# A change to a kernel

A Trainium2 kernel in raw Bass. Each change is traced through the code before it is run; then its result is given, and at the end why.

## The inputs

From the reference program:

~~~python
kernel_name = 'mk_seq_preln_d1_jaxref_r8_ef38d2'
~~~

The reference program's inputs, by name, type and shape:

~~~text
L0_attn_x: float32 [4, 512, 128]
L0_attn_Wq: float32 [128, 1024]
L0_attn_Wk: float32 [128, 1024]
L0_attn_Wv: float32 [128, 1024]
L0_attn_Wr: float32 [1024, 128]
L0_ffn_Wqkv: float32 [6, 128, 3072]
L0_ffn_q_scale: float32 [6, 64]
L0_ffn_k_scale: float32 [6, 64]
L0_ffn_Wo: float32 [6, 1024, 128]
L0_ffn_ln_g: float32 [6, 128]
L0_ffn_ln_b: float32 [6, 128]
L0_ffn_W1: float32 [6, 128, 682]
L0_ffn_b1: float32 [6, 682]
L0_ffn_W2: float32 [6, 341, 128]
L0_ffn_b2: float32 [6, 128]
~~~

## The kernel

This version passes the check below. Parts that the changes do not touch are left out, as marked.

~~~python
from contextlib import ExitStack
import concourse.bass as bass
from concourse import mybir
F32 = mybir.dt.float32
BF16 = mybir.dt.bfloat16
ALU = mybir.AluOpType
ACT = mybir.ActivationFunctionType
AX = mybir.AxisListType
P = 128
E = 128
HEADS = 16
DH = 64
INNER = HEADS * DH
PAIRS = HEADS // 2
BATCH = 4
SEQ = 512
TPB = SEQ // P
TILES = BATCH * TPB
DEPTH = 6
WIN = 32
GRP = 2 * WIN
SPAN = GRP + WIN
HG = 4
# ... lines 24 to 27 left out
PENALTY = -50.0
FORBID = -1e25
SCALE = 0.125
QK_SCALE = 8.0
LN_EPS = 1e-5
NORM2_EPS = 1e-24
UP_FIRST = 2
class Sig:
    def __init__(self, nc, ctx, name, per, owner, lag=1):
        self.sem = ctx.enter_context(nc.semaphore(name))
        self.per, self.owner, self.lag = per, owner, lag
    def at(self, unit, event=None):
        n = self.per - 1 if event is None else event
        return (unit + self.lag) * self.per + n + 1
def build(nc, x, wq, wk, wv, wr, wqkv, qscale, kscale, wo, lng, lnb, w1, b1, w2, b2, rot, out):
    pe, act, dve, pool, sp = nc.tensor, nc.scalar, nc.vector, nc.gpsimd, nc.sync
    with ExitStack() as keep:
        def sb(name, shape, dt=F32, ctx=keep):
            return ctx.enter_context(nc.sbuf_tensor(name, shape, dt))
        bank = [keep.enter_context(nc.psum_tensor(f'bank{i}', [P, 512], F32)) for i in range(8)]
        X = sb('X', [P, TILES, E])
        XM = sb('XM', [P, TILES, E])
        ident = sb('ident', [P, P])
        s_c = keep.enter_context(nc.semaphore('s_const'))
        passed = {}
        def settle(eng):
            k = str(eng.engine)
            if k not in passed:
                passed[k] = keep.enter_context(nc.semaphore(f'passed{len(passed)}'))
            eng.sem_inc(passed[k], 1)
        identb = sb('identb', [P, P], BF16)
        stats = sb('stats', [P, TPB, 6])
        mv = sb('mv', [P, TPB, 2])
        veps = sb('veps', [P, TPB])
        rstd = sb('rstd', [P, TPB])
        mhalf = sb('mhalf', [P, 64])
        def in_dma(engine, sem, dst, src):
            engine.dma_start(dst, src).then_inc(sem, 16)
        x_t = x.rearrange('b (t p) e -> p (b t) e', p=P)
        out_t = out.rearrange('b (t p) e -> p (b t) e', p=P)
        band = sb('band', [P, 2, HG, SPAN], BF16)
        XT = sb('XT', [P, SEQ + 1])
        XT2 = sb('XT2', [P, SEQ + 1])
        VN = [sb(f'VN{i}', [P, INNER]) for i in range(2)]
# ... lines 72 to 456 stand in the diff
            WQKV = sbl('WQKV', [P, 2, 3 * INNER])
            WO = sbl('WO', [P, 2, PAIRS, E])
            W1 = sbl('W1', [P, 2, 2 * FF])
            W2 = sbl('W2', [P, 2, len(FFC), E])
            QKS = sbl('QKS', [P, 2, 2, DH])
            B1 = sbl('B1', [P, 2, 2 * FF])
            B2 = sbl('B2', [P, 2, E])
            ROT = sbl('ROT', [P, 4, TPB, DH])
            RT = sbl('RT', [P, 4, TPB, DH])
# ... lines 466 to 487 left out
            s_i = ctx.enter_context(nc.semaphore('s_i'))
            s_m = ctx.enter_context(nc.semaphore('s_m'))
            s_w = ctx.enter_context(nc.semaphore('s_w'))
# ... lines 491 to 496 left out
            l_x_staged = sig('xs', 1, 'act')
# ... lines 498 to 1205 left out
            def dve_slot(s, t, last=False, with_ffn=True, first=False, after=False):
                ps, pt = (s, t - 1) if t else (s - 1, TPB - 1)
# ... lines 1208 to 1283 left out
            def pool_slot(s, t, last=False, with_ffn=True, first=False, after=False):
                ps, pt = (s, t - 1) if t else (s - 1, TPB - 1)
# ... lines 1286 to 1309 left out
            def dve_ln2(b):
                for t in range(TPB):
                    dve.bn_stats(stats[:, t, :], X[:, b * TPB + t, :]).then_inc(lst.sem, 1)
                dve.wait_ge(lst.sem, lst.at(b, TPB - 1))
                settle(dve)
                for t in range(TPB):
                    i = dve.bn_aggr(mv[:, t, :], stats[:, t, :])
# ... lines 1317 to 1319 left out
                dve.tensor_scalar(veps[:, :], mv[:, :, 1], LN_EPS, None, ALU.add).then_inc(lve.sem, 1)
                dve.wait_ge(lrs.sem, lrs.at(b))
                for t in range(TPB):
                    xt = X[:, b * TPB + t, :]
                    dve.tensor_scalar(xt, xt, mv[:, t, 0:1], rstd[:, t:t + 1], ALU.subtract, ALU.mult).then_inc(lx.sem, 1)
            def pool_ln2(b):
                pool.wait_ge(lve.sem, lve.at(b))
# ... lines 1327 to 1333 stand in the diff
                for c in range(6):
                    pe_front_chunk(0, 0, c)
                for t in range(TPB):
                    pe_slot(0, t, with_ffn=False, first=t == 0)
                with pe.Fori(0, STEPS - 2) as i:
                    for t in range(TPB):
                        pe_slot(1 + i, t)
                for t in range(TPB - 1):
                    pe_slot(STEPS - 1, t)
                pe_slot(STEPS - 1, TPB - 1, last=True)
# ... lines 1344 to 1350 stand in the diff
                act_front_x(0, 0)
                for c in range(6):
                    act_front_chunk(0, 0, c)
# ... lines 1354 to 1358 left out
                with act.Fori(0, STEPS - 2) as i:
# ... lines 1360 to 1366 left out
            def dve_layers_program():
                i = dve.tensor_copy(XM[:, :, :], X[:, :, :])
                i.then_inc(s_m, 1)
# ... lines 1370 to 1376 stand in the diff
                dve_front_x(0, 0)
                for k in range(2):
# ... lines 1379 to 1387 left out
                with dve.Fori(0, STEPS - 2) as i:
# ... lines 1389 to 1394 left out
                dve_ffn_alone(STEPS - 1)
            def pool_layers_program():
# ... lines 1397 to 1403 stand in the diff
                    for c in (2 * k, 2 * k + 1):
                        pool_front_products(0, 0, c)
# ... lines 1406 to 1410 left out
                with pool.Fori(0, STEPS - 2) as i:
# ... lines 1412 to 1418 left out
            def sp_layers_program():
                in_dma(sp, s_i, ROT[:, :, :, :], rot.rearrange('k (t p) d -> p k t d', p=P))
                in_dma(sp, s_i, LGB[0:DEPTH, :], lng)
                in_dma(sp, s_i, LGB[DEPTH:2 * DEPTH, :], lnb)
# ... lines 1423 to 1429 stand in the diff
                            sp_place_v(first + i, t)
                with sp.Fori(0, DEPTH - 1) as l:
                    for t in range(TPB + 1):
                        sp_place_v(l * BATCH + t // TPB, t % TPB)
                    sp.wait_ge(f_x_done.sem, f_x_done.at(l * BATCH - 1))
                    sp.wait_ge(l_cos_table.sem, l_cos_table.at(l * BATCH))
                    sp.wait_ge(s_w, (l + 1) * 16 * NW)
                    load_layer(sp, bass.ds(l + 1, 1), (l + 1) % 2, s_w)
                    for t in range(1, TPB):
                        sp_place_v(l * BATCH + 1, t)
                    steps_v(l * BATCH + 2, BATCH - 2)
                steps_v((DEPTH - 1) * BATCH, BATCH)
                sp.wait_ge(s_w, DEPTH * 16 * NW)
                sp.wait_ge(s_i, 48)
                for t in (TPB - 2, TPB - 1):
                    v_placed(sp, STEPS - 1, t)
            with nc.Block() as block:
                @block.tensor
                def _(pe_queue):
                    for s in [x for x in sigs if x.owner == 'pe']:
                        pe.sem_inc(s.sem, s.lag * s.per)
                    pe_layers_program()
                @block.scalar
                def _(act_queue):
                    for s in [x for x in sigs if x.owner == 'act']:
                        act.sem_inc(s.sem, s.lag * s.per)
                    act_layers_program()
                @block.vector
                def _(dve_queue):
                    for s in [x for x in sigs if x.owner == 'dve']:
                        dve.sem_inc(s.sem, s.lag * s.per)
                    dve_layers_program()
                @block.gpsimd
                def _(pool_queue):
                    for s in [x for x in sigs if x.owner == 'pool']:
                        pool.sem_inc(s.sem, s.lag * s.per)
                    pool_layers_program()
                @block.sync
                def _(sp_queue):
                    for s in [x for x in sigs if x.owner == 'sp']:
                        sp.sem_inc(s.sem, s.lag * s.per)
                    sp_layers_program()
        with ExitStack() as ctx:
            s_o = ctx.enter_context(nc.semaphore('s_o'))
            s_d = ctx.enter_context(nc.semaphore('s_d'))
            def dve_out_program():
                for b in range(BATCH):
                    r = slice(b * TPB, (b + 1) * TPB)
                    dve.tensor_tensor(XM[:, r, :], XM[:, r, :], X[:, r, :], ALU.add).then_inc(s_o, 1)
            def sp_out_program():
                for b in range(BATCH):
                    r = slice(b * TPB, (b + 1) * TPB)
                    sp.wait_ge(s_o, b + 1)
                    sp.dma_start(out_t[:, r, :], XM[:, r, :]).then_inc(s_d, 16)
                sp.wait_ge(s_d, 16 * BATCH)
            with nc.Block() as block:
                @block.tensor
                def _(pe_queue):
                    pass
                @block.scalar
                def _(act_queue):
                    pass
                @block.vector
                def _(dve_queue):
                    dve_out_program()
                @block.gpsimd
                def _(pool_queue):
                    pass
                @block.sync
                def _(sp_queue):
                    sp_out_program()
# ... lines 1501 to 1503 left out
def rotary_constants():
# ... lines 1505 to 1511 left out
    base = ((half + f(0.4 * DH)) / f(1.4 * DH)).astype(f)
    power = ((pos - SEQ // 2) / f(WIN // 2)).astype(f)
    scale = np.power(base[None, :].astype(np.float64), power[:, None])
    scale = np.concatenate([scale, scale], -1)
    sign = np.where(np.arange(DH) < DH // 2, -1.0, 1.0)
# ... lines 1517 to 1534 left out
~~~

## The check

Each version is built for the chip and then run in the instruction-level simulator with its race detector on. The run must end, and the outputs must be finite and agree with the reference within bounds. A version can fail by a data race, a semaphore race, a deadlock, NaN or inf, wrong values, a read of memory that it has not written, or a refusal by the build. The simulator fills memory that was never written with NaN and refuses most reads of bytes that still belong to an earlier tile.

## Change 1, to the kernel above

~~~diff
--- before.py
+++ after.py
@@ -72,385 +72,334 @@
         none = sb('none', [WIN, INNER])
         KZL = sb('KZL', [P, PAIRS, 2, WIN + SEQ])
         s_k = keep.enter_context(nc.semaphore('s_k'))
-        def clear_and_mask(eng):
-            eng.memset(KZL[:, :, :, :], 0.0).then_inc(s_k, 1)
-            eng.memset(XT[:, :], 0.0).then_inc(s_k, 1)
-            eng.memset(XT2[:, :], 0.0).then_inc(s_k, 1)
-            eng.memset(band[:, :, :, :], 0.0).then_inc(s_k, 1)
-            eng.memset(none[:, :], 0.0).then_inc(s_k, 1)
-            eng.memset(VN[1][:, :], 0.0).then_inc(s_k, 1)
-            eng.wait_ge(s_k, 6)
-            n = 6
-            for grp in range(2):
-                rows = slice(grp * GRP, (grp + 1) * GRP)
-                bm = band[rows, :, :, :].rearrange('p k h j -> p (k h) j')
-                for base, sign in ((0, 1), (WIN, -1)):
-                    eng.affine_select(out=bm, in_=bm, compare_op=ALU.is_ge, fill=FORBID, base=base, pattern=[[0, 2 * HG], [sign, SPAN]], channel_multiplier=-sign).then_inc(s_k, 1)
-                    n += 1
-                    eng.wait_ge(s_k, n)
-            eng.memset(band[0:GRP, 0, :, 0:WIN], FORBID).then_inc(s_k, 1)
+        UNITS = BATCH * PAIRS
+        STEPS1 = UNITS * TPB
+        AHEAD = 3
+        FAR = 3.0e38
+        def since(n):
+            return max(n, 0)
         with ExitStack() as ctx:
             def sbl(name, shape, dt=F32):
                 return sb(name, shape, dt, ctx)
+            def event(name):
+                return ctx.enter_context(nc.semaphore(name))
             W0 = sbl('W0', [P, 3, INNER])
             WR = sbl('WR', [P, PAIRS, E])
             XNT = sbl('XNT', [P, BATCH * SEQ])
             XN0 = sbl('XN0', [P, TPB, E])
-            WP = [sbl(f'WP{i}', [P, 3, P]) for i in range(2)]
-            XNS = [sbl(f'XNS{i}', [P, SEQ]) for i in range(2)]
             QT = [sbl(f'QT{i}', [P, SEQ]) for i in range(2)]
-            KZ = [sbl(f'KZ{i}', [P, 2, SEQ]) for i in range(2)]
-            V = [sbl(f'V{i}', [P, TPB, P]) for i in range(2)]
-            PR = [sbl(f'PR{i}', [P, SEQ]) for i in range(2)]
+            KT = [sbl(f'KT{i}', [P, SEQ]) for i in range(2)]
+            V = [sbl(f'V{i}', [P, TPB, P]) for i in range(3)]
+            PR = [[sbl(f'PR{i}{e}', [P, SEQ]) for e in range(2)] for i in range(4)]
             PTS = [[sbl(f'PTS{i}{e}', [P, TPB, SEQ]) for e in range(2)] for i in range(2)]
             OT = sbl('OT', [P, SEQ])
-            NM = sbl('NM', [P, 8])
-            RS = sbl('RS', [P, 8])
-            RI = sbl('RI', [P, 8])
-            causal = sbl('causal', [P, SEQ], BF16)
-            s_in = ctx.enter_context(nc.semaphore('s_x'))
-            s_w0 = ctx.enter_context(nc.semaphore('s_w0'))
-            ln_stats_done = Sig(nc, ctx, 'lnst', 5, 'dve')
-            ln_var_done = Sig(nc, ctx, 'lnve', 1, 'dve')
-            ln_rstd_done = Sig(nc, ctx, 'lnrs', 1, 'pool')
-            ln_scaled = Sig(nc, ctx, 'lnxn', 4, 'dve')
-            ln_turned = Sig(nc, ctx, 'lntr', 1, 'pe')
-            ln_kept = Sig(nc, ctx, 'lnev', 1, 'act')
-            def pe_ln_program():
-                with pe.Fori(0, BATCH) as b:
-                    pe.wait_ge(s_c, 9)
-                    pe.wait_ge(ln_scaled.sem, ln_scaled.at(b))
-                    pe.wait_ge(ln_kept.sem, ln_kept.at(b - 1))
-                    for t in range(TPB):
-                        i = pe.transpose(bank[7][:, t * P:(t + 1) * P], XN0[:, t, :], ident[:, :])
-                    i.then_inc(ln_turned.sem, 1)
-            def act_ln_program():
-                with act.Fori(0, BATCH) as b:
-                    act.wait_ge(ln_turned.sem, ln_turned.at(b))
-                    act.activation(XNT[:, bass.ds(b * SEQ, SEQ)], bank[7][:, :], ACT.Copy).then_inc(ln_kept.sem, 1)
-            def dve_ln_program():
-                with dve.Fori(0, BATCH) as b:
-                    dve.wait_ge(s_in, 32)
-                    for t in range(TPB):
-                        dve.bn_stats(stats[:, t, :], X[:, b * TPB + t, :]).then_inc(ln_stats_done.sem, 1)
-                    for t in range(TPB):
-                        dve.wait_ge(ln_stats_done.sem, ln_stats_done.at(b, t))
-                        settle(dve)
-                        i = dve.bn_aggr(mv[:, t, :], stats[:, t, :])
-                    i.then_inc(ln_stats_done.sem, 1)
-                    dve.wait_ge(ln_stats_done.sem, ln_stats_done.at(b))
-                    dve.wait_ge(ln_rstd_done.sem, ln_rstd_done.at(b - 1))
-                    dve.tensor_scalar(veps[:, :], mv[:, :, 1], LN_EPS, None, ALU.add).then_inc(ln_var_done.sem, 1)
-                    dve.wait_ge(ln_rstd_done.sem, ln_rstd_done.at(b))
-                    dve.wait_ge(ln_turned.sem, ln_turned.at(b - 1))
-                    for t in range(TPB):
-                        dve.tensor_scalar(XN0[:, t, :], X[:, b * TPB + t, :], mv[:, t, 0:1], rstd[:, t:t + 1], ALU.subtract, ALU.mult).then_inc(ln_scaled.sem, 1)
-            def pool_ln_program():
+            NM = sbl('NM', [P, 4, 2])
+            RS = sbl('RS', [P, 4, 2])
+            RI = sbl('RI', [P, 4, 2])
+            causal = sbl('causal', [P, SEQ + 3 * P])
+            s_x = [event(f's_x{b}') for b in range(BATCH)]
+            s_wqkv = [event(f's_w{i}') for i in range(3)]
+            s_wr = event('s_wr')
+            s_own = event('ln_stats')
+            s_var = event('ln_var')
+            s_rstd = event('ln_rstd')
+            s_xn = event('ln_scaled')
+            s_xt = event('ln_turned')
+            s_xnt = event('ln_kept')
+            s_q = event('q_done')
+            s_kd = event('k_done')
+            s_v = event('v_done')
+            s_qkept = event('q_kept')
+            s_kkept = event('k_kept')
+            s_vkept = event('v_kept')
+            s_s = event('scores_done')
+            s_max = event('max_done')
+            s_exp = event('exp_done')
+            s_recip = event('recip_done')
+            s_norm = event('probs_normed')
+            s_turn = event('probs_turned')
+            s_pt = [event(f'probs_kept{e}') for e in range(2)]
+            s_av = event('values_done')
+            s_okept = event('values_kept')
+            s_y = event('out_done')
+            s_res = event('residual_added')
+            def pe_ln_turn(b):
+                pe.wait_ge(s_xn, TPB * (b + 1))
+                if b:
+                    pe.wait_ge(s_vkept, PAIRS * (b - 1) + 7)
+                else:
+                    pe.wait_ge(s_c, 7)
+                for t in range(TPB):
+                    i = pe.transpose(bank[7][:, t * P:(t + 1) * P], XN0[:, t, :], ident[:, :])
+                i.then_inc(s_xt, 1)
+            def pe_project_q(u):
+                b, p = divmod(u, PAIRS)
+                if p == 0:
+                    pe.wait_ge(s_xnt, b + 1)
+                if u == 0:
+                    pe.wait_ge(s_wqkv[0], 16)
+                pe.wait_ge(s_okept, since(u - 2))
+                pe.matmul(bank[6][:, :], W0[:, 0, p * P:(p + 1) * P], XNT[:, b * SEQ:(b + 1) * SEQ], start=True, stop=True).then_inc(s_q, 1)
+            def pe_project_k(u):
+                b, p = divmod(u, PAIRS)
+                if u == 0:
+                    pe.wait_ge(s_wqkv[1], 16)
+                pe.wait_ge(s_res, since(u - 2))
+                pe.matmul(bank[7][:, :], W0[:, 1, p * P:(p + 1) * P], XNT[:, b * SEQ:(b + 1) * SEQ], start=True, stop=True).then_inc(s_kd, 1)
+            def pe_project_v(u):
+                b, p = divmod(u, PAIRS)
+                if u == 0:
+                    pe.wait_ge(s_wqkv[2], 16)
+                pe.wait_ge(s_kkept, u + 1)
+                for t in range(TPB):
+                    i = pe.matmul(bank[7][:, t * P:(t + 1) * P], XNT[:, b * SEQ + t * P:b * SEQ + (t + 1) * P], W0[:, 2, p * P:(p + 1) * P], start=True, stop=True)
+                i.then_inc(s_v, 1)
+            def pe_scores(g):
+                u, j = divmod(g, TPB)
+                if j == 0:
+                    pe.wait_ge(s_qkept, u + 1)
+                    pe.wait_ge(s_kkept, u + 1)
+                pe.wait_ge(s_max, since(2 * g - 2))
+                for e in range(2):
+                    h = slice(e * DH, (e + 1) * DH)
+                    pe.matmul(bank[2 * (g % 2) + e][:, :], QT[u % 2][h, j * P:(j + 1) * P], KT[u % 2][h, :], start=True, stop=True).then_inc(s_s, 1)
+            def pe_turn(g):
+                for e in range(2):
+                    pe.wait_ge(s_norm, 2 * g + e + 1)
+                    pe.wait_ge(s_pt[e], g)
+                    for k in range(TPB):
+                        i = pe.transpose(bank[4 + e][:, k * P:(k + 1) * P], PR[g % 4][e][:, k * P:(k + 1) * P], ident[:, :])
+                    i.then_inc(s_turn, 1)
+            def pe_values(u, k):
+                if k == 0:
+                    pe.wait_ge(s_vkept, u + 1)
+                    pe.wait_ge(s_pt[0], TPB * (u + 1))
+                    pe.wait_ge(s_pt[1], TPB * (u + 1))
+                    pe.wait_ge(s_qkept, min(u + 3, UNITS))
+                for e in range(2):
+                    i = pe.matmul(bank[6][e * DH:(e + 1) * DH, :], V[u % 3][:, k, e * DH:(e + 1) * DH], PTS[u % 2][e][:, k, :], start=k == 0, stop=k == TPB - 1)
+                if k == TPB - 1:
+                    i.then_inc(s_av, 1)
+            def pe_project_out(u):
+                if u == 0:
+                    pe.wait_ge(s_wr, 16)
+                pe.wait_ge(s_okept, u + 1)
+                pe.wait_ge(s_vkept, min(u + 3, UNITS))
+                if u % PAIRS == 4 and u < UNITS - PAIRS:
+                    pe.wait_ge(s_xnt, u // PAIRS + 2)
+                for t in range(TPB):
+                    i = pe.matmul(bank[7][:, t * P:(t + 1) * P], OT[:, t * P:(t + 1) * P], WR[:, u % PAIRS, :], start=True, stop=True)
+                i.then_inc(s_y, 1)
+            def pe_dense_program():
+                pe_ln_turn(0)
+                for g in range(-5, STEPS1 + TPB):
+                    u, j = divmod(g, TPB)
+                    if 0 <= g + AHEAD < STEPS1:
+                        pe_scores(g + AHEAD)
+                    if 0 <= g < STEPS1:
+                        pe_turn(g)
+                    if j == 0:
+                        if u + 1 < UNITS:
+                            pe_project_k(u + 1)
+                        if u >= 1:
+                            pe_values(u - 1, 0)
+                    if j == 1:
+                        if u + 1 < UNITS:
+                            pe_project_v(u + 1)
+                        if u >= 1:
+                            pe_values(u - 1, 1)
+                    if j == 2:
+                        if u >= 1:
+                            pe_values(u - 1, 2)
+                            pe_values(u - 1, 3)
+                        if 0 <= u < UNITS - PAIRS and u % PAIRS == 5:
+                            pe_ln_turn(u // PAIRS + 1)
+                    if j == 3:
+                        if u >= 1:
+                            pe_project_out(u - 1)
+                        if u + 2 < UNITS:
+                            pe_project_q(u + 2)
+            def act_ln_keep(b):
+                act.wait_ge(s_xt, b + 1)
+                act.activation(XNT[:, b * SEQ:(b + 1) * SEQ], bank[7][:, :], ACT.Copy).then_inc(s_xnt, 1)
+            def act_keep_q(u):
+                act.wait_ge(s_q, u + 1)
+                act.wait_ge(s_s, since(8 * (u - 1)))
+                act.activation(QT[u % 2][:, :], bank[6][:, :], ACT.Copy).then_inc(s_qkept, 1)
+            def act_keep_v(u):
+                act.wait_ge(s_v, u + 1)
+                act.wait_ge(s_av, since(u - 2))
+                act.activation(V[u % 3][:, :, :], bank[7][:, :].rearrange('p (t d) -> p t d', t=TPB), ACT.Copy).then_inc(s_vkept, 1)
+            def act_keep_values(u):
+                act.wait_ge(s_av, u + 1)
+                act.wait_ge(s_y, u)
+                act.activation(OT[:, :], bank[6][:, :], ACT.Copy).then_inc(s_okept, 1)
+            def act_keep_probs(g):
+                u, j = divmod(g, TPB)
+                act.wait_ge(s_turn, 2 * g + 2)
+                act.wait_ge(s_av, since(u - 1))
+                act.activation(PTS[u % 2][1][:, :, j * P:(j + 1) * P], bank[5][:, :].rearrange('p (k q) -> p k q', k=TPB), ACT.Copy).then_inc(s_pt[1], 1)
+            def act_exp(g, e):
+                act.wait_ge(s_max, 2 * g + e + 1)
+                act.activation(PR[g % 4][e][:, :], PR[g % 4][e][:, :], ACT.Exp, bias=NM[:, g % 4, e:e + 1], scale=-1.0, accum_out=RS[:, g % 4, e:e + 1]).then_inc(s_exp, 1)
+            def act_dense_program():
+                act_ln_keep(0)
+                for g in range(-5, STEPS1 + TPB):
+                    u, j = divmod(g, TPB)
+                    if j == 0 and u + 1 < UNITS:
+                        act_keep_q(u + 1)
+                    if j == 2 and u + 1 < UNITS:
+                        act_keep_v(u + 1)
+                    if j == 3:
+                        if u >= 1:
+                            act_keep_values(u - 1)
+                        if 0 <= u < UNITS - PAIRS and u % PAIRS == 5:
+                            act_ln_keep(u // PAIRS + 1)
+                    if 0 <= g < STEPS1:
+                        act_keep_probs(g)
+                    if 0 <= g + AHEAD < STEPS1:
+                        act_exp(g + AHEAD, 0)
+                        act_exp(g + AHEAD, 1)
+            def dve_ln_stats(b):
+                dve.wait_ge(s_x[b], 16)
+                for t in range(TPB):
+                    dve.bn_stats(stats[:, t, :], X[:, b * TPB + t, :]).then_inc(s_own, 1)
+            def dve_ln_var(b):
+                dve.wait_ge(s_own, 5 * b + 4)
+                for t in range(TPB):
+                    i = dve.bn_aggr(mv[:, t, :], stats[:, t, :])
+                i.then_inc(s_own, 1)
+                dve.wait_ge(s_own, 5 * b + 5)
+                dve.tensor_scalar(veps[:, :], mv[:, :, 1], LN_EPS, None, ALU.add).then_inc(s_var, 1)
+            def dve_ln_scale(b, t):
+                dve.wait_ge(s_rstd, b + 1)
+                dve.wait_ge(s_xt, b)
+                dve.tensor_scalar(XN0[:, t, :], X[:, b * TPB + t, :], mv[:, t, 0:1], rstd[:, t:t + 1], ALU.subtract, ALU.mult).then_inc(s_xn, 1)
+            def dve_keep_k(u):
+                dve.wait_ge(s_kd, u + 1)
+                dve.wait_ge(s_s, since(8 * (u - 1)))
+                dve.tensor_scalar(KT[u % 2][:, :], bank[7][:, :], SCALE, None, ALU.mult).then_inc(s_kkept, 1)
+            def dve_mask_max(g, e):
+                j = g % TPB
+                if g == 0 and e == 0:
+                    dve.wait_ge(s_c, 7)
+                dve.wait_ge(s_s, 2 * g + e + 1)
+                dve.wait_ge(s_turn, since(2 * (g - 4) + e + 1))
+                dve.tensor_tensor_reduce(out=PR[g % 4][e][:, :], in0=bank[2 * (g % 2) + e][:, :], in1=causal[:, 3 * P - j * P:3 * P - j * P + SEQ], scale=-1.0, scalar=FAR, op0=ALU.add, op1=ALU.min, accum_out=NM[:, g % 4, e:e + 1]).then_inc(s_max, 1)
+            def dve_reciprocal(g):
+                dve.wait_ge(s_exp, 2 * g + 2)
+                dve.wait_ge(s_norm, since(2 * (g - 4) + 2))
+                dve.reciprocal(RI[:, g % 4, :], RS[:, g % 4, :]).then_inc(s_recip, 1)
+            def dve_keep_probs(g):
+                u, j = divmod(g, TPB)
+                dve.wait_ge(s_turn, 2 * g + 1)
+                dve.wait_ge(s_av, since(u - 1))
+                dve.tensor_copy(PTS[u % 2][0][:, :, j * P:(j + 1) * P], bank[4][:, :].rearrange('p (k q) -> p k q', k=TPB)).then_inc(s_pt[0], 1)
+            def dve_residual(u):
+                b = u // PAIRS
+                dve.wait_ge(s_y, u + 1)
+                dve.wait_ge(s_res, u)
+                xb = X[:, b * TPB:(b + 1) * TPB, :]
+                dve.tensor_tensor(xb, xb, bank[7][:, :].rearrange('p (t e) -> p t e', t=TPB), ALU.add).then_inc(s_res, 1)
+            def dve_dense_program():
+                dve_ln_stats(0)
+                dve_ln_var(0)
+                for t in range(TPB):
+                    dve_ln_scale(0, t)
+                for g in range(-5, STEPS1 + TPB + 1):
+                    u, j = divmod(g, TPB)
+                    if j == 0 and u >= 2:
+                        dve_residual(u - 2)
+                    if 0 <= g + AHEAD < STEPS1:
+                        dve_mask_max(g + AHEAD, 0)
+                    if 0 <= g + AHEAD - 1 < STEPS1:
+                        dve_reciprocal(g + AHEAD - 1)
+                    if 0 <= g + AHEAD < STEPS1:
+                        dve_mask_max(g + AHEAD, 1)
+                    if 0 <= g < STEPS1:
+                        dve_keep_probs(g)
+                    if j == 0 and u + 1 < UNITS:
+                        dve_keep_k(u + 1)
+                    if 0 <= u < UNITS - PAIRS:
+                        b, p = divmod(u, PAIRS)
+                        if p == 1 and j == 1:
+                            dve_ln_stats(b + 1)
+                        if p == 1 and j == 3:
+                            dve_ln_var(b + 1)
+                        if p in (3, 4) and j in (1, 3):
+                            dve_ln_scale(b + 1, 2 * (p - 3) + j // 2)
+            def pool_constants():
                 pool.memset(ident[:, :], 0.0).then_inc(s_c, 1)
                 pool.memset(identb[:, :], 0.0).then_inc(s_c, 1)
                 pool.memset(causal[:, :], 0.0).then_inc(s_c, 1)
                 pool.memset(mhalf[:, :], -0.5).then_inc(s_c, 1)
-                for i in range(2):
-                    pool.memset(KZ[i][:, :, :], 0.0).then_inc(s_c, 1)
-                pool.wait_ge(s_c, 6)
+                pool.wait_ge(s_c, 4)
                 for m in (ident, identb):
                     pool.affine_select(out=m[:, :], in_=m[:, :], compare_op=ALU.not_equal, fill=1.0, base=0, pattern=[[-1, P]], channel_multiplier=1).then_inc(s_c, 1)
-                pool.affine_select(out=causal[:, :], in_=causal[:, :], compare_op=ALU.is_ge, fill=PENALTY, base=0, pattern=[[-1, SEQ]], channel_multiplier=1).then_inc(s_c, 1)
-                with pool.Fori(0, BATCH) as b:
-                    pool.wait_ge(s_c, 9)
-                    pool.wait_ge(ln_var_done.sem, ln_var_done.at(b))
-                    pool.tensor_tensor(rstd[:, :], veps[:, :], mhalf[:, 0:TPB], ALU.pow).then_inc(ln_rstd_done.sem, 1)
-            def sp_ln_program():
-                for i in range(2):
-                    in_dma(sp, s_in, X[:, 8 * i:8 * i + 8, :], x_t[:, 8 * i:8 * i + 8, :])
+                pool.affine_select(out=causal[:, :], in_=causal[:, :], compare_op=ALU.is_ge, fill=PENALTY, base=3 * P, pattern=[[-1, SEQ + 3 * P]], channel_multiplier=1).then_inc(s_c, 1)
+            def pool_ln_rstd(b):
+                pool.wait_ge(s_var, b + 1)
+                pool.tensor_tensor(rstd[:, :], veps[:, :], mhalf[:, 0:TPB], ALU.pow).then_inc(s_rstd, 1)
+            def pool_normalise(g, e):
+                pool.wait_ge(s_recip, g + 1)
+                pool.tensor_scalar(PR[g % 4][e][:, :], PR[g % 4][e][:, :], RI[:, g % 4, e:e + 1], 1.0, ALU.mult, ALU.mult).then_inc(s_norm, 1)
+            def pool_clear(i):
+                if i < PAIRS:
+                    pool.memset(KZL[:, i, :, :], 0.0).then_inc(s_k, 1)
+                if i == PAIRS:
+                    pool.memset(XT[:, :], 0.0).then_inc(s_k, 1)
+                    pool.memset(XT2[:, :], 0.0).then_inc(s_k, 1)
+                if i == PAIRS + 1:
+                    pool.memset(band[:, :, :, :], 0.0).then_inc(s_k, 1)
+                if i == PAIRS + 2:
+                    pool.memset(none[:, :], 0.0).then_inc(s_k, 1)
+                if i == PAIRS + 3:
+                    pool.memset(VN[1][:, :], 0.0).then_inc(s_k, 1)
+                if i >= PAIRS + 4 and i < PAIRS + 8:
+                    grp, m = divmod(i - PAIRS - 4, 2)
+                    base, sign = ((0, 1), (WIN, -1))[m]
+                    bm = band[grp * GRP:(grp + 1) * GRP, :, :, :].rearrange('p k h j -> p (k h) j')
+                    pool.wait_ge(s_k, i + 1)
+                    pool.affine_select(out=bm, in_=bm, compare_op=ALU.is_ge, fill=FORBID, base=base, pattern=[[0, 2 * HG], [sign, SPAN]], channel_multiplier=-sign).then_inc(s_k, 1)
+                if i == PAIRS + 8:
+                    pool.wait_ge(s_k, i + 1)
+                    pool.memset(band[0:GRP, 0, :, 0:WIN], FORBID).then_inc(s_k, 1)
+            def pool_dense_program():
+                pool_constants()
+                pool_ln_rstd(0)
+                for g in range(-2, STEPS1):
+                    u, j = divmod(g, TPB)
+                    if 0 <= g + AHEAD - 1 < STEPS1:
+                        pool_normalise(g + AHEAD - 1, 0)
+                        pool_normalise(g + AHEAD - 1, 1)
+                    if 0 <= u < UNITS - PAIRS and u % PAIRS == 2 and j == 0:
+                        pool_ln_rstd(u // PAIRS + 1)
+                    if g >= 16:
+                        pool_clear((g - 16) // 2 if g % 2 == 0 else 99)
+            def sp_dense_program():
+                in_dma(sp, s_x[0], X[:, 0:TPB, :], x_t[:, 0:TPB, :])
                 for i, w in enumerate((wq, wk, wv)):
-                    in_dma(sp, s_w0, W0[:, i, :], w)
-                in_dma(sp, s_w0, WR[:, :, :], wr.rearrange('(c p) e -> p c e', p=P))
-                sp.wait_ge(s_w0, 64)
+                    in_dma(sp, s_wqkv[i], W0[:, i, :], w)
+                in_dma(sp, s_x[1], X[:, TPB:2 * TPB, :], x_t[:, TPB:2 * TPB, :])
+                in_dma(sp, s_wr, WR[:, :, :], wr.rearrange('(c p) e -> p c e', p=P))
+                for b in range(2, BATCH):
+                    in_dma(sp, s_x[b], X[:, b * TPB:(b + 1) * TPB, :], x_t[:, b * TPB:(b + 1) * TPB, :])
             with nc.Block() as block:
                 @block.tensor
                 def _(pe_queue):
-                    for s in [x for x in (ln_stats_done, ln_var_done, ln_rstd_done, ln_scaled, ln_turned, ln_kept) if x.owner == 'pe']:
-                        pe.sem_inc(s.sem, s.lag * s.per)
-                    pe_ln_program()
+                    pe_dense_program()
                 @block.scalar
                 def _(act_queue):
-                    for s in [x for x in (ln_stats_done, ln_var_done, ln_rstd_done, ln_scaled, ln_turned, ln_kept) if x.owner == 'act']:
-                        act.sem_inc(s.sem, s.lag * s.per)
-                    act_ln_program()
+                    act_dense_program()
                 @block.vector
                 def _(dve_queue):
-                    for s in [x for x in (ln_stats_done, ln_var_done, ln_rstd_done, ln_scaled, ln_turned, ln_kept) if x.owner == 'dve']:
-                        dve.sem_inc(s.sem, s.lag * s.per)
-                    dve_ln_program()
+                    dve_dense_program()
                 @block.gpsimd
                 def _(pool_queue):
-                    for s in [x for x in (ln_stats_done, ln_var_done, ln_rstd_done, ln_scaled, ln_turned, ln_kept) if x.owner == 'pool']:
-                        pool.sem_inc(s.sem, s.lag * s.per)
-                    pool_ln_program()
+                    pool_dense_program()
                 @block.sync
                 def _(sp_queue):
-                    for s in [x for x in (ln_stats_done, ln_var_done, ln_rstd_done, ln_scaled, ln_turned, ln_kept) if x.owner == 'sp']:
-                        sp.sem_inc(s.sem, s.lag * s.per)
-                    sp_ln_program()
-            NJ = 2 * TPB
-            pair_staged = Sig(nc, ctx, 'wps', 2, 'pool')
-            pair_projected = Sig(nc, ctx, 'pj', 3, 'pe')
-            pair_out_act = Sig(nc, ctx, 'pja', 3, 'act')
-            pair_out_dve = Sig(nc, ctx, 'pjd', 1, 'dve')
-            score_done = Sig(nc, ctx, 'sc', NJ, 'pe', 2)
-            max_done = Sig(nc, ctx, 'nm', NJ, 'dve')
-            exp_done = Sig(nc, ctx, 'ex', NJ, 'act')
-            recip_done = Sig(nc, ctx, 'ri', NJ, 'dve')
-            probs_normed = Sig(nc, ctx, 'pn', NJ, 'dve')
-            probs_turned = Sig(nc, ctx, 'pt', NJ, 'pe')
-            probs_kept = [Sig(nc, ctx, f'ptc{e}', TPB, own) for e, own in enumerate(('dve', 'act'))]
-            values_done = Sig(nc, ctx, 'av', 1, 'pe', 2)
-            values_out = Sig(nc, ctx, 'ov', 1, 'act')
-            projected_out = Sig(nc, ctx, 'yy', 1, 'pe')
-            residual_added = Sig(nc, ctx, 'xa', 1, 'dve')
-            sigs0 = (pair_staged, pair_projected, pair_out_act, pair_out_dve, score_done, max_done, exp_done, recip_done, probs_normed, probs_turned, *probs_kept, values_done, values_out, projected_out, residual_added)
-            def pool_stage(u, par):
-                pool.wait_ge(pair_projected.sem, pair_projected.at(u - 1))
-                w = pool.tensor_copy(WP[par][:, :, :], W0[:, :, bass.ds(u % PAIRS * P, P)])
-                w.then_inc(pair_staged.sem, 1)
-                pool.tensor_copy(XNS[par][:, :], XNT[:, bass.ds(u // PAIRS * SEQ, SEQ)]).then_inc(pair_staged.sem, 1)
-            def pe_project(u, par, c):
-                pb = bank[c % 2]
-                pe.wait_ge(pair_staged.sem, pair_staged.at(u))
-                if c == 0:
-                    pe.wait_ge(pair_out_act.sem, pair_out_act.at(u - 1, 2))
-                    pe.matmul(pb[:, :], WP[par][:, 0, :], XNS[par][:, :], start=True, stop=True).then_inc(pair_projected.sem, 1)
-                if c == 1:
-                    pe.wait_ge(pair_out_act.sem, pair_out_act.at(u - 1, 1))
-                    pe.wait_ge(pair_out_dve.sem, pair_out_dve.at(u - 1))
-                    pe.matmul(pb[:, :], WP[par][:, 1, :], XNS[par][:, :], start=True, stop=True).then_inc(pair_projected.sem, 1)
-                if c == 2:
-                    pe.wait_ge(pair_out_act.sem, pair_out_act.at(u, 0))
-                    for t in range(TPB):
-                        i = pe.matmul(pb[:, t * P:(t + 1) * P], XNS[par][:, t * P:(t + 1) * P], WP[par][:, 2, :], start=True, stop=True)
-                    i.then_inc(pair_projected.sem, 1)
-            def act_project(u, par, c):
-                pb = bank[c % 2]
-                act.wait_ge(pair_projected.sem, pair_projected.at(u, c))
-                if c == 0:
-                    act.wait_ge(score_done.sem, score_done.at(u - 2))
-                    act.activation(QT[par][:, :], pb[:, :], ACT.Copy).then_inc(pair_out_act.sem, 1)
-                if c == 1:
-                    act.activation(KZ[par][DH:P, 1, :], pb[DH:P, :], ACT.Copy, scale=SCALE).then_inc(pair_out_act.sem, 1)
-                if c == 2:
-                    act.wait_ge(values_done.sem, values_done.at(u - 2))
-                    act.activation(V[par][:, :, :], pb[:, :].rearrange('p (t d) -> p t d', t=TPB), ACT.Copy).then_inc(pair_out_act.sem, 1)
-            def dve_project(u, par, c):
-                pb = bank[c % 2]
-                if c == 1:
-                    dve.wait_ge(pair_projected.sem, pair_projected.at(u, 1))
-                    dve.wait_ge(score_done.sem, score_done.at(u - 2))
-                    dve.tensor_scalar(KZ[par][0:DH, 0, :], pb[0:DH, :], SCALE, None, ALU.mult).then_inc(pair_out_dve.sem, 1)
-            def pe_scores(u, par, j):
-                qt, e = divmod(j, 2)
-                sbk = bank[2 + j % 2]
-                pe.wait_ge(pair_out_act.sem, pair_out_act.at(u, 1))
-                pe.wait_ge(pair_out_dve.sem, pair_out_dve.at(u))
-                if j >= 2:
-                    pe.wait_ge(exp_done.sem, exp_done.at(u, j - 2))
-                else:
-                    pe.wait_ge(exp_done.sem, exp_done.at(u - 1, NJ - 2 + j))
-                pe.matmul(sbk[:, :], QT[par][:, qt * P:(qt + 1) * P], KZ[par][:, e, :], start=True, stop=False, skip_group_check=True)
-                pe.matmul(sbk[:, qt * P:SEQ], identb[:, :], causal[:, 0:SEQ - qt * P], start=False, stop=True, skip_group_check=True).then_inc(score_done.sem, 1)
-            def act_softmax(u, par, j):
-                sbk = bank[2 + j % 2]
-                act.wait_ge(max_done.sem, max_done.at(u, j))
-                act.wait_ge(recip_done.sem, recip_done.at(u - 1, j))
-                if j >= 2:
-                    act.wait_ge(probs_turned.sem, probs_turned.at(u, j - 2))
-                else:
-                    act.wait_ge(probs_turned.sem, probs_turned.at(u - 1, NJ - 2 + j))
-                act.activation(PR[j % 2][:, :], sbk[:, :], ACT.Exp, bias=NM[:, j:j + 1], accum_out=RS[:, j:j + 1]).then_inc(exp_done.sem, 1)
-            def dve_softmax(u, par, j):
-                sbk = bank[2 + j % 2]
-                dve.wait_ge(score_done.sem, score_done.at(u, j))
-                dve.wait_ge(exp_done.sem, exp_done.at(u - 1, j))
-                dve.tensor_reduce(NM[:, j:j + 1], sbk[:, :], AX.X, ALU.max, negate=True).then_inc(max_done.sem, 1)
-            def dve_normalise(u, par, j):
-                dve.wait_ge(exp_done.sem, exp_done.at(u, j))
-                dve.wait_ge(probs_normed.sem, probs_normed.at(u - 1, j))
-                dve.reciprocal(RI[:, j:j + 1], RS[:, j:j + 1]).then_inc(recip_done.sem, 1)
-                dve.wait_ge(recip_done.sem, recip_done.at(u, j))
-                dve.tensor_scalar(PR[j % 2][:, :], PR[j % 2][:, :], RI[:, j:j + 1], None, ALU.mult).then_inc(probs_normed.sem, 1)
-            def pe_transpose_p(u, par, j):
-                qt, e = divmod(j, 2)
-                tb = bank[4 + j % 2]
-                pe.wait_ge(probs_normed.sem, probs_normed.at(u, j))
-                if qt:
-                    pe.wait_ge(probs_kept[e].sem, probs_kept[e].at(u, qt - 1))
-                else:
-                    pe.wait_ge(probs_kept[e].sem, probs_kept[e].at(u - 1))
-                for k in range(TPB):
-                    i = pe.transpose(tb[:, k * P:(k + 1) * P], PR[j % 2][:, k * P:(k + 1) * P], ident[:, :])
-                i.then_inc(probs_turned.sem, 1)
-            def act_transpose_p(u, par, j):
-                qt, e = divmod(j, 2)
-                tb = bank[4 + j % 2]
-                if e == 1:
-                    act.wait_ge(probs_turned.sem, probs_turned.at(u, j))
-                    act.wait_ge(values_done.sem, values_done.at(u - 2))
-                    dst = PTS[par][e][:, :, qt * P:(qt + 1) * P]
-                    src = tb[:, :].rearrange('p (k q) -> p k q', k=TPB)
-                    (act.tensor_copy(dst, src) if e == 0 else act.activation(dst, src, ACT.Copy)).then_inc(probs_kept[e].sem, 1)
-            def dve_transpose_p(u, par, j):
-                qt, e = divmod(j, 2)
-                tb = bank[4 + j % 2]
-                if e == 0:
-                    dve.wait_ge(probs_turned.sem, probs_turned.at(u, j))
-                    dve.wait_ge(values_done.sem, values_done.at(u - 2))
-                    dst = PTS[par][e][:, :, qt * P:(qt + 1) * P]
-                    src = tb[:, :].rearrange('p (k q) -> p k q', k=TPB)
-                    (dve.tensor_copy(dst, src) if e == 0 else dve.activation(dst, src, ACT.Copy)).then_inc(probs_kept[e].sem, 1)
-            def pe_times_v(u, par, k):
-                if k == 0:
-                    pe.wait_ge(pair_out_act.sem, pair_out_act.at(u, 2))
-                    for e in range(2):
-                        pe.wait_ge(probs_kept[e].sem, probs_kept[e].at(u))
-                    pe.wait_ge(values_out.sem, values_out.at(u - 1))
-                for e in range(2):
-                    i = pe.matmul(bank[6][e * DH:(e + 1) * DH, :], V[par][:, k, e * DH:(e + 1) * DH], PTS[par][e][:, k, :], start=k == 0, stop=k == TPB - 1)
-                if k == TPB - 1:
-                    i.then_inc(values_done.sem, 1)
-            def act_times_v(u, par, k):
-                if k == TPB - 1:
-                    act.wait_ge(values_done.sem, values_done.at(u))
-                    act.wait_ge(projected_out.sem, projected_out.at(u - 1))
-                    act.activation(OT[:, :], bank[6][:, :], ACT.Copy).then_inc(values_out.sem, 1)
-            def pe_project_out(u, par):
-                pe.wait_ge(values_out.sem, values_out.at(u))
-                pe.wait_ge(residual_added.sem, residual_added.at(u - 1))
-                for t in range(TPB):
-                    i = pe.matmul(bank[7][:, t * P:(t + 1) * P], OT[:, t * P:(t + 1) * P], WR[:, u % PAIRS, :], start=True, stop=True)
-                i.then_inc(projected_out.sem, 1)
-            def dve_project_out(u, par):
-                dve.wait_ge(projected_out.sem, projected_out.at(u))
-                dve.wait_ge(residual_added.sem, residual_added.at(u - 1))
-                l_x_staged = X[:, bass.ds(u // PAIRS * TPB, TPB), :]
-                dve.tensor_tensor(l_x_staged, l_x_staged, bank[7][:, :].rearrange('p (t e) -> p t e', t=TPB), ALU.add).then_inc(residual_added.sem, 1)
-            def pe_head(u, par, j):
-                pe_scores(u, par, j)
-            def act_head(u, par, j):
-                act_softmax(u, par, j)
-            def dve_head(u, par, j):
-                dve_softmax(u, par, j)
-            def pe_pair(u, par, prev=True, nxt=True):
-                for j in range(NJ):
-                    ahead = (u, par, j + 2) if j + 2 < NJ else (u + 1, 1 - par, j + 2 - NJ)
-                    if nxt or j + 2 < NJ:
-                        pe_head(*ahead)
-                    pe_transpose_p(u, par, j)
-                    if prev and j < TPB:
-                        pe_times_v(u - 1, 1 - par, j)
-                    if nxt and j in (3, 4, 5):
-                        pe_project(u + 1, 1 - par, j - 3)
-                    if prev and j == 6:
-                        pe_project_out(u - 1, 1 - par)
-            def act_pair(u, par, prev=True, nxt=True):
-                for j in range(NJ):
-                    ahead = (u, par, j + 2) if j + 2 < NJ else (u + 1, 1 - par, j + 2 - NJ)
-                    if nxt or j + 2 < NJ:
-                        act_head(*ahead)
-                    act_transpose_p(u, par, j)
-                    if prev and j < TPB:
-                        act_times_v(u - 1, 1 - par, j)
-                    if nxt and j in (3, 4, 5):
-                        act_project(u + 1, 1 - par, j - 3)
-            def dve_pair(u, par, prev=True, nxt=True):
-                for j in range(NJ):
-                    ahead = (u, par, j + 2) if j + 2 < NJ else (u + 1, 1 - par, j + 2 - NJ)
-                    if nxt or j + 2 < NJ:
-                        dve_head(*ahead)
-                    dve_transpose_p(u, par, j)
-                    if nxt or j + 2 < NJ:
-                        dve_normalise(*ahead)
-                    if nxt and j in (3, 4, 5):
-                        dve_project(u + 1, 1 - par, j - 3)
-                    if prev and j == 6:
-                        dve_project_out(u - 1, 1 - par)
-            def pool_pair(u, par, prev=True, nxt=True):
-                if nxt:
-                    pool_stage(u + 1, 1 - par)
-            def pe_attn_program():
-                for c in range(3):
-                    pe_project(0, 0, c)
-                for j in range(2):
-                    pe_head(0, 0, j)
-                last = BATCH * PAIRS - 1
-                pe_pair(0, 0, prev=False)
-                with pe.Fori(0, last // 2) as v:
-                    for i in (1, 2):
-                        pe_pair(2 * v + i, i % 2)
-                pe_pair(last, last % 2, nxt=False)
-                for k in range(TPB):
-                    pe_times_v(last, last % 2, k)
-                pe_project_out(last, last % 2)
-            def act_attn_program():
-                for c in range(3):
-                    act_project(0, 0, c)
-                for j in range(2):
-                    act_head(0, 0, j)
-                last = BATCH * PAIRS - 1
-                act_pair(0, 0, prev=False)
-                with act.Fori(0, last // 2) as v:
-                    for i in (1, 2):
-                        act_pair(2 * v + i, i % 2)
-                act_pair(last, last % 2, nxt=False)
-                for k in range(TPB):
-                    act_times_v(last, last % 2, k)
-            def dve_attn_program():
-                for c in range(3):
-                    dve_project(0, 0, c)
-                for j in range(2):
-                    dve_head(0, 0, j)
-                    dve_normalise(0, 0, j)
-                last = BATCH * PAIRS - 1
-                dve_pair(0, 0, prev=False)
-                with dve.Fori(0, last // 2) as v:
-                    for i in (1, 2):
-                        dve_pair(2 * v + i, i % 2)
-                dve_pair(last, last % 2, nxt=False)
-                dve_project_out(last, last % 2)
-            def pool_attn_program():
-                pool_stage(0, 0)
-                clear_and_mask(pool)
-                last = BATCH * PAIRS - 1
-                pool_pair(0, 0, prev=False)
-                with pool.Fori(0, last // 2) as v:
-                    for i in (1, 2):
-                        pool_pair(2 * v + i, i % 2)
-                pool_pair(last, last % 2, nxt=False)
-            with nc.Block() as block:
-                @block.tensor
-                def _(pe_queue):
-                    for s in [x for x in sigs0 if x.owner == 'pe']:
-                        pe.sem_inc(s.sem, s.lag * s.per)
-                    pe_attn_program()
-                @block.scalar
-                def _(act_queue):
-                    for s in [x for x in sigs0 if x.owner == 'act']:
-                        act.sem_inc(s.sem, s.lag * s.per)
-                    act_attn_program()
-                @block.vector
-                def _(dve_queue):
-                    for s in [x for x in sigs0 if x.owner == 'dve']:
-                        dve.sem_inc(s.sem, s.lag * s.per)
-                    dve_attn_program()
-                @block.gpsimd
-                def _(pool_queue):
-                    for s in [x for x in sigs0 if x.owner == 'pool']:
-                        pool.sem_inc(s.sem, s.lag * s.per)
-                    pool_attn_program()
-                @block.sync
-                def _(sp_queue):
-                    for s in [x for x in sigs0 if x.owner == 'sp']:
-                        sp.sem_inc(s.sem, s.lag * s.per)
-                    pass
+                    sp_dense_program()
         with ExitStack() as ctx:
             def sbl(name, shape, dt=F32):
                 return sb(name, shape, dt, ctx)
@@ -1327,7 +1276,7 @@
                 pool.wait_ge(lx.sem, lx.at(b - 1))
                 pool.tensor_tensor(rstd[:, :], veps[:, :], mhalf[:, 0:TPB], ALU.pow).then_inc(lrs.sem, 1)
             def pe_layers_program():
-                pe.wait_ge(s_k, 11)
+                pe.wait_ge(s_k, 18)
                 pe.wait_ge(s_i, 48)
                 pe_ln_gains()
                 pe_front_x(0, 0)
@@ -1344,7 +1293,7 @@
                 pe_slot(STEPS, 0, after=True)
                 pe_ffn_alone(STEPS - 1)
             def act_layers_program():
-                act.wait_ge(s_k, 11)
+                act.wait_ge(s_k, 18)
                 act.wait_ge(s_i, 48)
                 act_ln_gains()
                 act_stage_x(0, 0)
@@ -1370,7 +1319,7 @@
                 dve.wait_ge(s_m, 1)
                 with dve.Fori(0, BATCH) as b:
                     dve_ln2(b)
-                dve.wait_ge(s_k, 11)
+                dve.wait_ge(s_k, 18)
                 dve.wait_ge(s_i, 48)
                 dve_ln_gains()
                 dve_rotary_tables(0)
@@ -1397,7 +1346,7 @@
                 with pool.Fori(0, BATCH) as b:
                     pool_ln2(b)
                 pool.wait_ge(lx.sem, lx.at(BATCH - 1))
-                pool.wait_ge(s_k, 11)
+                pool.wait_ge(s_k, 18)
                 pool.wait_ge(s_i, 48)
                 pool_rotary_tables(0)
                 for k in range(2):
@@ -1423,7 +1372,7 @@
                 for i in range(2):
                     sp.sem_inc(s_v[i], 48)
                 load_layer(sp, 0, 0, s_w)
-                sp.wait_ge(s_k, 11)
+                sp.wait_ge(s_k, 18)
                 def steps_v(first, n):
                     with sp.Fori(0, n) as i:
                         for t in range(TPB):
~~~

### Trace

1. The diff, hunk by hunk.
 - Constants: `clear_and_mask` goes. `UNITS`=32, `STEPS1`=128, `AHEAD`=3 and `FAR` arrive.
 - Buffers of the first stage: WP, XNS and KZ go. KT, three V, eight PR, wide `causal` [128, 896] fp32 and 4-slot NM, RS, RI come.
 - Its code: the LN block and the looped attention block become one unrolled block. Banks 0-3 hold scores, 4-5 turned probabilities, 6 Q and values, 7 LN, K, V and the output projection. Plain counters replace the `Sig` objects.
 - Pool constants (`s_c`) and clears (`s_k`) move into that block.
 - The five later hunks raise `s_k` waits from 11 to 18.

2. Does `s_c` reach 7, and `s_k` 18? The four memsets and three selects give 7. `pool_clear` runs i=0..16 at g=16, 18, ..., 48. The KZL pieces give 8, XT and XT2 make 10, then band 11, none 12, VN 13. Four selects wait for 13, 14, 15 and 16, bringing 17; the final memset waits for 17 and brings 18. Odd g passes 99, which does nothing. Both counts close.

3. Is the mask right? A column c keeps zero when 384 + p - c >= 0. The slice for j begins at 384-128j, so key k is kept when p+128j >= k. That is causal; j=0 ends at 896, the buffer's end. On the evident reading, `scale=-1.0` and `op1=ALU.min` leave minus scores in PR and minus the maximum in NM. `act_exp` with scale -1 then gives exp(score - max). The instruction reads one PSUM tensor and one SBUF tensor, within the Trainium skill's PSUM limit of one PSUM tensor input per VectorE instruction. Its exact argument semantics are not printed, so no fault is drawn from it.

4. Score and softmax reuse. `pe_scores(g)` waits `s_max` >= 2g-2, covering both reads of step g-2 in the same banks. `dve_mask_max(g,e)` waits for the turn of g-4, which follows normalise, reciprocal and exp, so PR, NM and RS are free. `dve_reciprocal` waits `s_norm` for g-4 before RI. Score matmuls of e=0 and e=1 use different row tiles but different banks. This closes.

5. SBUF buffers. KT and QT wait `8*(u-1)` scores, all of units 0..u-2. V[u%3] waits `s_av` u-2, PTS u-1, OT `s_y` u. XN0 waits `s_xt` b. Each DMA input has its own semaphore, with X by batch. `veps` is published through `s_var` and `rstd` through `s_rstd`. `bn_aggr` waits `5*b + 4` and the add waits `5*b + 5`. All close.

6. Bank 6. `pe_project_q(u+2)` waits `s_okept` >= u, so values u-1 are out. `pe_values(u-1,0)` waits `s_qkept` u+2, so Q(u+1) is out. At start Q(1), at g=-1, comes after scores(0), which waited `s_qkept` 1. Q(2), at g=3, comes after scores(4) at g=1, which waited 2. Closes.

7. Bank 7, middle trip u=10. At g=40 K(11) waits `s_res` 9, so residual 8 has read the bank. At g=41 V(11) waits `s_kkept` 12. At g=43 `pe_project_out(9)` waits `s_vkept` 12. In LN trips `pe_ln_turn` waits `s_vkept` 8(b-1)+7, and the output projection waits the matching `s_xnt`. The cycle K, V, LN, output is closed here.

8. Bank 7, first trips. -5 gives (-2,3): Q(0), after `s_xnt` 1. g=-4: K(0). g=-3: scores(0), then V(0), which writes bank 7. ACT reads V(0) at j=2 of u=-1, so g=-2. At g=0 PE issues `pe_project_k(1)`, again into bank 7. Its only wait is `pe.wait_ge(s_res, since(u - 2))`, which is 0. No output projection stands between, so `s_vkept` is not waited there. Does another wait imply that `act_keep_v(0)` finished?

9. PE waits up to g=0: scores(0) needs `s_qkept` 1 and `s_kkept` 1; scores(2) needs `s_max` 2; scores(3) needs `s_max` 4; `pe_turn(0)` needs `s_norm` 1 and 2 and `s_pt` 0.
 - `s_norm` 2 follows `s_recip` 1, which follows `s_exp` 2, which is exp(0,1) in ACT's iteration g=-3. That precedes `act_keep_v(0)` in iteration g=-2.
 - `s_max` 4 comes from DVE after reciprocal(0), which again needs only `s_exp` 2.
 - The other waits name nothing later on ACT.
 So no chain leads from ACT's read of bank 7 (V(0)) to PE's write of K(1). ACT is FIFO, but the last ACT event PE depends on is earlier than the read. K(1) writes the same 128 partitions and 512 columns: the race stands, even if usual timing leaves a gap. Were the write to land first, V[0] would be wrong as well.

10. Does it repeat? K(2) at g=4 follows V(1), kept at ACT g=2. `pe_turn(4)` waits `s_pt[1]` >= 4, from ACT's step 3, after that keep. That trip closes.

11. Last trips, where no K is issued. `pe_project_out(30)` at g=127 follows residual 29 through `s_pt[0]` >= 127, since DVE performs residual 29 at g=124. `pe_project_out(31)` at g=131 waits `s_okept` 32 and `s_vkept` 32. Residual 30 runs on DVE at g=128, after `dve_keep_probs(127)`, the last DVE event PE requires (`s_pt[0]` 128). ACT's `act_keep_values(31)` waits only PE's `s_av` and `s_y`. No wait for `s_res` 31 precedes the write to bank 7, so DVE's read of bank 7 and PE's write are unordered: a second instance.

12. Could the run hang before either? PE step g needs turn inputs from Pool step g-2, DVE step g-2 and ACT step g-3. K(u+1) is issued before DVE's `dve_keep_k` waits for it, and V waits for that. LN statistics (p=1), rstd (p=2), scaling (p=3,4) and turn (p=5) run in order. Every producer is reachable, and in this block each semaphore is raised by one engine's compute instructions or by a single DMA, so neither a deadlock nor a semaphore race appears. SBUF cannot be totalled from the printed lines, but WP, XNS and KZ leave as PR grows.

13. Ranking: the g=0 overwrite of V(0) in bank 7 by K(1) comes first, and the g=131 overwrite of output 30 comes last. Both lack ordering on every schedule, whether or not the accesses overlap in time. The Trainium skill's PSUM page says the hardware does not arbitrate such sharing of a bank. The forecast is a data race reported on bank 7.

Verdict before the run: it fails with a data race (chance of passing: 8 in 100).

### Result

The version failed with a data race.

~~~text
PsumBankConflict: PSUM bank conflict (core 0): PE WRITE(bank7) and the earlier Activation READ(bank7) both use PSUM bank 7, partitions 0-31, and nothing orders them: the earlier instruction is Activation instruction #5 and engine PE is only synchronized with Activation instructions through #4.
Prior Instruction I-2948 : ACT Activation wait:S[values_done]>=0 out=[dt.float32@V0_set:[[512, 128], [1, 512]]] in=[dt.float32@bank7_set:[[512, 128], [1, 512]], 0, 1, 0] func=ActivationFunctionType.Copy  update:S[v_kept]++1
Current Instruction I-100 :  PE Matmult wait:S[residual_added]>=0 out=[dt.float32@bank7_set:[[512, 128], [1, 512]]] in=[dt.float32@XNT_set:[[2048, 128], [1, 512]], dt.float32@W0_set+1152:[[3072, 128], [1, 128]]] start_tensor_calc=True stop_tensor_calc=True tile_size=(128, 128) tile_position=(0, 0)  update:S[k_done]++1
~~~

## Trying a fix

Steps 8 and 9 found it: Activation #5 is V(0)'s keep, PE's matmul is K(1), waiting only `residual_added` >= 0, and #4 is exp(0,1). `pe_project_k` needs the preceding V kept. Step 11's final projection needs the preceding residual; `pe_project_out` supplies that.

~~~diff
--- before.py
+++ after.py
@@ -146,4 +146,5 @@
                     pe.wait_ge(s_wqkv[1], 16)
                 pe.wait_ge(s_res, since(u - 2))
+                pe.wait_ge(s_vkept, u)
                 pe.matmul(bank[7][:, :], W0[:, 1, p * P:(p + 1) * P], XNT[:, b * SEQ:(b + 1) * SEQ], start=True, stop=True).then_inc(s_kd, 1)
             def pe_project_v(u):
@@ -186,4 +187,5 @@
                 pe.wait_ge(s_okept, u + 1)
                 pe.wait_ge(s_vkept, min(u + 3, UNITS))
+                pe.wait_ge(s_res, u)
                 if u % PAIRS == 4 and u < UNITS - PAIRS:
                     pe.wait_ge(s_xnt, u // PAIRS + 2)
~~~

K(u) now follows the read of V(u-1), and output u follows residual u-1, so both bank 7 overwrites are ordered. Neither wait closes a cycle: ACT keeps V(0) at g=-2 after PE issues it at g=-3, and DVE adds residual 30 at g=128 before output 31 at g=131. Each counter has one incrementing engine. What remains is a later fault hidden by the first, in the reduction's semantics or in left-out `s_c` or `s_k` waits. Chance of passing: 83 in 100.

The patched version failed with a data race.

~~~text
RaceCondition: Serialization hazard (Pool instruction with Q7 core 4 reading SBUF partitions 64-79 then Pool instruction with Q7 core 0 reading SBUF partitions 64-79): the earlier instruction is Pool instruction #124 and engine Pool is only synchronized with Pool instructions through #120 when the current instruction issues; two Q7 cores both reading, or both writing, the same 16 SBUF partitions at the same time can corrupt data and hang the Pool engine (seen on trn2 hardware). Make the Pool engine wait for the earlier instruction's completion before it issues the current one.
Earlier instruction:
[cut]
~~~

### A second try, on top of the first

The bank 7 conflict of K(1) is gone; a fault it hid shows, before output 31 is reached. Pool #124 and the current instruction read partitions 64-79 through cores 4 and 0; the instruction texts are cut. Cores count from the operand's start partition, so the current one likely is `pool_clear(14)`'s select on `band[64:128]`, issued at g=44. The change put it after `pool_normalise(46, 1)`, whose core 4 reads 64-79. Its `s_k` >= 15 covers only select 13; four normalises of g=43 and g=44 follow that, matching #120 against #124. A repair needs completed normalises before each such select, and a completed select before the next full-width instruction. Select 15 at g=46 has both gaps. After g's normalises, `s_norm` counts 2*(g+3), or 38+4*i.

~~~diff
--- before.py
+++ after.py
@@ -363,5 +363,7 @@
                     bm = band[grp * GRP:(grp + 1) * GRP, :, :, :].rearrange('p k h j -> p (k h) j')
                     pool.wait_ge(s_k, i + 1)
+                    pool.wait_ge(s_norm, 2 * (16 + 2 * i + AHEAD))
                     pool.affine_select(out=bm, in_=bm, compare_op=ALU.is_ge, fill=FORBID, base=base, pattern=[[0, 2 * HG], [sign, SPAN]], channel_multiplier=-sign).then_inc(s_k, 1)
+                    pool.wait_ge(s_k, i + 2)
                 if i == PAIRS + 8:
                     pool.wait_ge(s_k, i + 1)
~~~

At i=14 the wait is `s_norm` >= 94, exactly the normalises issued through g=44; afterwards `s_k` >= 16 is that select's own increment. Both waits name earlier Pool work, so Pool cannot hang on them, and the total of 18 stays. Selects 12 and 13 gain the same harmless waits; the last memset starts at partition 0. A further fault may still be hidden: output 31's ordering, the reduction's values, or left-out lines of the later stage. Chance of passing: 80 in 100.

The patched version passed the check.

The pass bears out both causes, though the patched version was not run on a chip. It cures the faults and adds order that is not needed: selects 12 and 13 start at partition 0 and need neither the `s_norm` wait nor the wait after them. What it gives up without need is overlap of Pool's cores around those two. No run tested `pe.wait_ge(s_res, u)` alone. The second try took the reported select to be 14, and the gap from #120 to #124 fits that: select 13, then the four normalises of g=43 and g=44. The added waits cover select 15 as well.

## Why change 1 failed

Two rules decide the case. A PSUM bank access must be ordered against another engine's access to the same 32-partition quadrant of that bank. Before the change, `pe_project` waited for the ACT read of V, `pair_out_act.at(u - 1, 2)`, and bank 7 was used in the attention block for the output projection alone, behind `residual_added`. On a chip nothing else orders such a pair, though the longer chain to K(1) may keep the two apart in time (not run).

The Trainium skill's GPSIMD page says that consecutive Pool instructions are not a barrier between the cores. `clear_and_mask` waited on `s_k` after each select, and no full-width Pool instruction stood among them. The change spread the selects among the normalises.

The trace in hindsight. The forecast was right about the first fault, and steps 8 and 9 decided it. Step 11's second instance follows from the printed waits; no message reached it, and the patched version orders it with `pe.wait_ge(s_res, u)`. The trace missed the Pool hazard: step 2 counted `s_k` without asking where `band[64:128]` starts, and step 13's ranking leaves it out. Step 3 rested on unprinted argument semantics of `tensor_tensor_reduce`, and step 12 could not total SBUF. The later pass supports the first in the simulator, and that the version was built shows that SBUF fits.

To carry over. When several producers take turns in one PSUM bank, trace the first and last trips separately: a wait clamped to zero, or a rotation with a member missing, can drop the ordering that the steady state gets from another instruction. When Pool work is interleaved, compare the start partitions of instructions with no completion wait between them too: a different start can put different Q7 cores on the same partitions.
